# A change to a kernel

A Trainium2 kernel in Tile. Each change is traced through the code before it is run; then its result is given, and at the end why.

## The inputs

From the reference program:

~~~python
kernel_name = 'mk_adj_preln_d2_adj_512_f85b59'
def setup_inputs(seed: int = 0):
    np.random.seed(seed)
    _w = jnp.asarray
    def _rec_inputs():
        import jax
        import jax.numpy as jnp
        _gk = jax.random.key(seed)
        x = -0.0003929 + 0.9999 * jax.random.normal(jax.random.fold_in(_gk, 1), (128, 128, 512), jnp.float32)
        _w = (1.0 + jnp.arange(128, dtype=jnp.float32)) ** -0.5
        _w = _w / _w.mean()
        _pij = jnp.clip(0.0625 * _w[:, None] * _w[None, :], 0.0, 1.0)
        _a = jax.random.uniform(jax.random.fold_in(_gk, 2), (128, 128)) < _pij
        _a = jnp.logical_or(_a, jnp.swapaxes(_a, -1, -2))
        _a = jnp.logical_or(_a, jnp.eye(128, dtype=bool))
        _af = _a.astype(jnp.float32)
        _af = _af * jax.random.uniform(jax.random.fold_in(_gk, 3), (128, 128), jnp.float32, 0.05, 1)
        adj = _af
        return x, adj
    x, adj = _rec_inputs()
    def _L0_gnn_setup():
        import jax, jax.numpy as jnp
        import numpy as np
        B, N, F_IN, F_OUT = (16, 2048, 512, 512)
        key = jax.random.key(seed)
        k1, k2, k3 = jax.random.split(key, 3)
        x = jax.random.normal(k1, (B, N, F_IN), dtype=jnp.float32)
        adj = jax.random.uniform(k2, (N, N), dtype=jnp.float32)
        bound = np.sqrt(6.0 / F_OUT)
        weight = jax.random.uniform(k3, (F_IN, F_OUT), dtype=jnp.float32, minval=-bound, maxval=bound)
        bias = jnp.zeros((F_OUT,), dtype=jnp.float32)
        return {'x': x, 'adj': adj, 'weight': weight, 'bias': bias}
    _L0_gnn_all = _L0_gnn_setup()
    _L0_gnn_in = {k: v for k, v in _L0_gnn_all.items() if k in ('weight', 'bias', )}
    del _L0_gnn_all
    def _L1_gnn_setup():
        import jax, jax.numpy as jnp
        import numpy as np
        B, N, D, H = (4, 2048, 512, 8)
        HD = D // H
        key = jax.random.key(seed)
        ks = jax.random.split(key, 10)
        x = jax.random.normal(ks[0], (B, N, D), dtype=jnp.float32)
        adj = (jax.random.uniform(ks[1], (N, N)) < 0.1).astype(jnp.float32)
        s = 1.0 / np.sqrt(D)
        Wq = jax.random.normal(ks[2], (D, D), dtype=jnp.float32) * s
        Wk = jax.random.normal(ks[3], (D, D), dtype=jnp.float32) * s
        Wv = jax.random.normal(ks[4], (D, D), dtype=jnp.float32) * s
        Wo = jax.random.normal(ks[5], (D, D), dtype=jnp.float32) * s
        bq = jnp.zeros((D,), jnp.float32)
        bk = jnp.zeros((D,), jnp.float32)
        bv = jnp.zeros((D,), jnp.float32)
        bo = jnp.zeros((D,), jnp.float32)
        return {'x': x, 'adj': adj, 'Wq': Wq, 'bq': bq, 'Wk': Wk, 'bk': bk, 'Wv': Wv, 'bv': bv, 'Wo': Wo, 'bo': bo}
    _L1_gnn_all = _L1_gnn_setup()
    _L1_gnn_in = {k: v for k, v in _L1_gnn_all.items() if k in ('Wq', 'bq', 'Wk', 'bk', 'Wv', 'bv', 'Wo', 'bo', )}
    del _L1_gnn_all
    return {
        "x": x,
        "adj": adj,
        "L0_gnn_weight": _L0_gnn_in["weight"],
        "L0_gnn_bias": _L0_gnn_in["bias"],
        "L1_gnn_Wq": _L1_gnn_in["Wq"],
        "L1_gnn_bq": _L1_gnn_in["bq"],
        "L1_gnn_Wk": _L1_gnn_in["Wk"],
        "L1_gnn_bk": _L1_gnn_in["bk"],
        "L1_gnn_Wv": _L1_gnn_in["Wv"],
        "L1_gnn_bv": _L1_gnn_in["bv"],
        "L1_gnn_Wo": _L1_gnn_in["Wo"],
        "L1_gnn_bo": _L1_gnn_in["bo"],
    }
~~~

## The kernel

This version passes the check below.

~~~python
from contextlib import ExitStack
import concourse.bass as bass
import concourse.tile as tile
from concourse import mybir
from concourse.masks import make_identity
from concourse._compat import with_exitstack
F32 = mybir.dt.float32
AF = mybir.ActivationFunctionType
ALU = mybir.AluOpType
AX = mybir.AxisListType
EPS = 1e-5
NEG = 1e9
A11, A12, S1, A22, S2, S3, S4 = range(7)
W11, W21, W22, T1, T2, T3, T4 = range(7)
PRODUCTS = ((A11, W11), (A12, W21), (S1, T1), (S2, T2), (A22, T4), (S3, T3), (S4, W22))
@with_exitstack
def kernel_body(
    ctx: ExitStack,
    tc: tile.TileContext,
    x: bass.AP,
    adj: bass.AP,
    w0: bass.AP,
    b0: bass.AP,
    wq: bass.AP,
    bq: bass.AP,
    wk: bass.AP,
    bk: bass.AP,
    wv: bass.AP,
    bv: bass.AP,
    wo: bass.AP,
    bo: bass.AP,
    out: bass.AP,
):
    nc = tc.nc
    B, N, D = x.shape
    P = 128
    H = 8
    HD = D // H
    NC = D // P
    GB = 4
    NG = B // GB
    SCALE = HD ** -0.5
    const = ctx.enter_context(tc.tile_pool(name="const", bufs=1))
    xp = ctx.enter_context(tc.tile_pool(name="xp", bufs=8))
    hp = ctx.enter_context(tc.tile_pool(name="hp", bufs=3))
    op = ctx.enter_context(tc.tile_pool(name="op", bufs=1))
    qp = ctx.enter_context(tc.tile_pool(name="qp", bufs=1))
    ap = ctx.enter_context(tc.tile_pool(name="ap", bufs=3))
    tp = ctx.enter_context(tc.tile_pool(name="tp", bufs=2))
    sp = ctx.enter_context(tc.tile_pool(name="sp", bufs=6))
    ps_c = ctx.enter_context(tc.tile_pool(name="ps_c", bufs=4, space=bass.MemoryType.PSUM))
    ps_t = ctx.enter_context(tc.tile_pool(name="ps_t", bufs=2, space=bass.MemoryType.PSUM))
    ps_s = ctx.enter_context(tc.tile_pool(name="ps_s", bufs=1, space=bass.MemoryType.PSUM))
    def small_bank(name):
        return ps_t.tile([P, 512], F32, tag="bank", name=name)
    adj_sb = const.tile([P, N], F32, name="adj_sb")
    nc.sync.dma_start(adj_sb, adj)
    xts = {}
    def load_x(g):
        for half in range(2):
            t = xp.tile([P, 2, D], F32, tag="xt", name=f"xt_{g}_{half}")
            b = g * GB + 2 * half
            nc.sync.dma_start(t, x[b : b + 2].rearrange("b n f -> n b f"))
            xts[g, half] = t
    load_x(0)
    w_sb = {}
    w12 = {}
    def load_w(name, w):
        t = const.tile([P, 7, 2, 256], F32, name=f"w_{name}")
        u = hp.tile([P, 2, 256], F32, tag="h", name=f"w12_{name}")
        q = w.rearrange("(k c p) (o f) -> k o p c f", p=P, c=2, f=256)
        nc.scalar.dma_start(t[:, W11], q[0, 0])
        nc.scalar.dma_start(u, q[0, 1])
        nc.scalar.dma_start(t[:, W22], q[1, 1])
        nc.scalar.dma_start(t[:, W21], q[1, 0])
        w_sb[name], w12[name] = t, u
    def combine_w(name):
        t, u = w_sb[name], w12[name]
        nc.vector.tensor_tensor(t[:, T1], u, t[:, W11], ALU.subtract)
        nc.vector.tensor_tensor(t[:, T2], t[:, W22], t[:, T1], ALU.subtract)
        nc.vector.tensor_tensor(t[:, T3], t[:, W22], u, ALU.subtract)
        nc.vector.tensor_tensor(t[:, T4], t[:, W21], t[:, T2], ALU.subtract)
    def load_b(name, b):
        t = const.tile([P, D], F32, name=f"b_{name}")
        nc.scalar.dma_start(t, b.partition_broadcast(P))
        return t
    load_w("0", w0)
    b0_bc = load_b("0", b0)
    ident = const.tile([P, P], F32, name="ident")
    make_identity(nc, ident)
    mhalf = const.tile([P, 2], F32, name="mhalf")
    nc.vector.memset(mhalf, -0.5)
    deg = const.tile([P, 1], F32, name="deg")
    nc.vector.tensor_reduce(deg, adj_sb, AX.X, ALU.add)
    pos = const.tile([P, 1], F32, name="pos")
    nc.vector.tensor_scalar(pos, deg, 0.0, None, ALU.is_gt)
    degc = const.tile([P, 1], F32, name="degc")
    nc.vector.tensor_scalar(degc, deg, 1.1754944e-38, None, ALU.max)
    dis = const.tile([P, 1], F32, name="dis")
    nc.gpsimd.tensor_tensor(dis, degc, mhalf[:, 0:1], ALU.pow)
    disz = const.tile([P, 1], F32, name="disz")
    nc.vector.tensor_tensor(disz, dis, pos, ALU.mult)
    an = const.tile([P, N], F32, name="an")
    nc.vector.tensor_scalar(an, adj_sb, disz, None, ALU.mult)
    pt_an = small_bank("pt_an")
    nc.tensor.transpose(pt_an[:, :N], an, ident)
    ant = const.tile([P, N], F32, name="ant")
    nc.vector.tensor_scalar(ant, pt_an[:, :N], disz, None, ALU.mult)
    msk = const.tile([P, N], F32, name="msk")
    nc.vector.tensor_scalar(msk, adj_sb, 1.0, NEG, ALU.subtract, ALU.mult)
    combine_w("0")
    def norm_scale_shift(src, name):
        st = sp.tile([P, 2, 6], F32, tag="st", name=f"st_{name}")
        mv = sp.tile([P, 2, 2], F32, tag="mv", name=f"mv_{name}")
        for j in range(2):
            nc.vector.bn_stats(st[:, j, :], src[:, j, :])
            nc.vector.bn_aggr(mv[:, j, :], st[:, j, :])
        ve = sp.tile([P, 2], F32, tag="ve", name=f"ve_{name}")
        nc.vector.tensor_scalar(ve, mv[:, :, 1], EPS, None, ALU.add)
        rs = sp.tile([P, 2], F32, tag="rs", name=f"rs_{name}")
        nc.gpsimd.tensor_tensor(rs, ve, mhalf, ALU.pow)
        nb = sp.tile([P, 2], F32, tag="nb", name=f"nb_{name}")
        nc.vector.scalar_tensor_tensor(nb, mv[:, :, 0], -1.0, rs, ALU.mult, ALU.mult)
        return rs, nb
    def normalised(src, j, scale_shift, name):
        rs, nb = scale_shift
        h = hp.tile([P, D], F32, tag="h", name=name)
        nc.scalar.activation(h, src[:, j, :], AF.Relu, bias=nb[:, j : j + 1], scale=rs[:, j : j + 1])
        return h
    def add_bias(t, bias):
        nc.gpsimd.tensor_tensor(t, t, bias.unsqueeze(1).to_broadcast([P, 2, D]), ALU.add)
    def operands(name):
        return op.tile([P, 7, 2, 2, P], F32, tag=f"op_{name[0]}", name=f"op_{name}")
    def blocks_of(t, b):
        half, j = divmod(b, 2)
        return t[:, 2 * half : 2 * half + 2, :, j, :]
    def combine_a(t):
        nc.vector.tensor_tensor(t[:, S3], t[:, A11], t[:, S1], ALU.subtract)
        nc.vector.tensor_tensor(t[:, S1], t[:, S1], t[:, A22], ALU.add)
        nc.vector.tensor_tensor(t[:, S2], t[:, S1], t[:, A11], ALU.subtract)
        nc.vector.tensor_tensor(t[:, S4], t[:, A12], t[:, S2], ALU.subtract)
    def products(bank, a, w, n, first, weights_stay):
        i, k = PRODUCTS[n]
        for c in range(2):
            for r in range(2):
                if weights_stay:
                    lhsT, rhs = w[:, k, c, r * P : (r + 1) * P], a[:, i, c].rearrange("p j n -> p (j n)")
                else:
                    lhsT, rhs = a[:, i, c, r, :], w[:, k, c, :]
                nc.tensor.matmul(
                    bank[:, r, :],
                    lhsT,
                    rhs,
                    start=first and c == 0 and r == 0,
                    stop=True,
                    skip_group_check=True,
                )
    def projection(name, a, w, first_read, second_read, weights_stay):
        banks = {}
        def step(n):
            def bank(key):
                if key not in banks:
                    banks[key] = ps_c.tile([P, 2, 256], F32, tag="chain", name=f"c{key}_{name}")
                return banks[key]
            key = "abdacad"[n]
            fresh = key not in banks
            t = bank(key)
            products(t, a(), w_sb[w], n, fresh, weights_stay)
            if n == 0:
                first_read((0, 0), t)
            elif n == 1:
                second_read((0, 0), t)
            elif n == 2:
                first_read((1, 1), t)
            elif n == 3:
                first_read((0, 1), t)
            elif n == 4:
                first_read((1, 0), t)
            elif n == 5:
                second_read((1, 0), t)
                second_read((1, 1), t)
            else:
                second_read((0, 1), t)
        return [lambda n=n: step(n) for n in range(7)]
    scale1, op_a, op_h, op_o = {}, {}, {}, {}
    def ln1(g, half):
        scale1[g, half] = norm_scale_shift(xts[g, half], f"1_{g}_{half}")
    def gcn_mix(g, b):
        half, j = divmod(b, 2)
        if b == 0:
            op_a[g] = operands(f"a_{g}")
        h = normalised(xts[g, half], j, scale1[g, half], f"h_{g}_{b}")
        pa = small_bank(f"pa_{g}_{b}")
        for c in range(NC):
            nc.tensor.matmul(pa[:, c * P : (c + 1) * P], h[:, c * P : (c + 1) * P], ant, start=True, stop=True)
        nc.vector.tensor_copy(blocks_of(op_a[g], b), pa.rearrange("p (y c n) -> p y c n", y=2, c=2))
        if j == 1:
            add_bias(xts[g, half], b0_bc)
        if b == GB - 1:
            combine_a(op_a[g])
    def residual_reads(g):
        def read(block, bank):
            half, y = block
            t = xts[g, half][:, :, y * 256 : (y + 1) * 256]
            nc.vector.tensor_tensor(t, bank, t, ALU.add)
        return read
    def gcn_weight(g):
        read = residual_reads(g)
        return projection(f"w_{g}", lambda: op_a[g], "0", read, read, False)
    h2s = {}
    def ln2(g, half):
        t = xts[g, half]
        s = norm_scale_shift(t, f"2_{g}_{half}")
        h2s[g, half] = s
    def transpose_h(g, b):
        half, j = divmod(b, 2)
        if b == 0:
            op_h[g] = operands(f"h_{g}")
        h2 = normalised(xts[g, half], j, h2s[g, half], f"h2_{g}_{b}")
        pt = small_bank(f"pt_{g}_{b}")
        for c in range(NC):
            nc.tensor.transpose(pt[:, c * P : (c + 1) * P], h2[:, c * P : (c + 1) * P], ident)
        nc.scalar.copy(blocks_of(op_h[g], b), pt.rearrange("p (y c n) -> p y c n", y=2, c=2))
        if j == 1:
            add_bias(xts[g, half], bo_bc)
        if b == GB - 1:
            combine_a(op_h[g])
    qs, ks, vs = {}, {}, {}
    def qk(g, i):
        nm, store = (("q", qs), ("k", ks))[i]
        def region(block):
            half, y = block
            return store[g][:, 2 * y : 2 * y + 2, half * 256 : (half + 1) * 256]
        def first_read(block, bank):
            if g not in store:
                store[g] = qp.tile([P, NC, GB * P], F32, tag=nm, name=f"{nm}_{g}")
            dst = region(block)
            for r in range(2):
                oc = 2 * block[1] + r
                nc.scalar.activation(
                    dst[:, r, :], bank[:, r, :], AF.Identity, bias=bqk[:, i, oc : oc + 1], scale=1.0
                )
        def second_read(block, bank):
            dst = region(block)
            nc.vector.tensor_tensor(dst, bank, dst, ALU.add)
        return projection(f"{nm}_{g}", lambda: op_h[g], nm, first_read, second_read, True)
    def values(g):
        def region(block):
            half, y = block
            return vs[g][:, 2 * half : 2 * half + 2, y * 256 : (y + 1) * 256]
        def first_read(block, bank):
            if g not in vs:
                vs[g] = qp.tile([P, GB, D], F32, tag="v", name=f"v_{g}")
            nc.scalar.copy(region(block), bank)
        def second_read(block, bank):
            dst = region(block)
            nc.vector.tensor_tensor(dst, bank, dst, ALU.add)
        return projection(f"v_{g}", lambda: op_h[g], "v", first_read, second_read, False)
    atts, aTs = {}, {}
    def scores(g, b):
        cols = slice(b * P, (b + 1) * P)
        pss = ps_s.tile([P, 2, NC, P], F32, tag="pss", name=f"pss_{g}_{b}")
        for c in range(NC):
            for p in range(2):
                rows = slice(p * HD, (p + 1) * HD)
                nc.tensor.matmul(pss[:, p, c, :], qs[g][rows, c, cols], ks[g][rows, c, cols], start=True, stop=True)
        att = ap.tile([P, H, P], F32, tag="att", name=f"att_{g}_{b}")
        nc.vector.scalar_tensor_tensor(
            att,
            pss.rearrange("q p c k -> q (p c) k"),
            SCALE,
            msk.unsqueeze(1).to_broadcast([P, H, P]),
            ALU.mult,
            ALU.add,
        )
        nmx = sp.tile([P, H], F32, tag="nmx", name=f"nmx_{g}_{b}")
        nc.vector.tensor_reduce(nmx, att, AX.X, ALU.max, negate=True)
        sm = sp.tile([P, H], F32, tag="sm", name=f"sm_{g}_{b}")
        for h in range(H):
            nc.scalar.activation(
                att[:, h, :], att[:, h, :], AF.Exp, bias=nmx[:, h : h + 1], scale=1.0, accum_out=sm[:, h : h + 1]
            )
        rsm = sp.tile([P, H], F32, tag="rsm", name=f"rsm_{g}_{b}")
        nc.vector.reciprocal(rsm, sm)
        nc.gpsimd.tensor_tensor(att, att, rsm.unsqueeze(2).to_broadcast([P, H, P]), ALU.mult)
        atts[g, b] = att
    def transpose_att(g, b):
        att = atts.pop((g, b))
        aT = tp.tile([P, H, P], F32, tag="aT", name=f"aT_{g}_{b}")
        for p in range(2):
            pt = small_bank(f"paT_{g}_{b}_{p}")
            for c in range(NC):
                nc.tensor.transpose(pt[:, c * P : (c + 1) * P], att[:, p * NC + c, :], ident)
            dst = aT[:, p * NC : (p + 1) * NC, :].rearrange("k c q -> k (c q)")
            if p == 0:
                nc.scalar.copy(dst, pt)
            else:
                nc.vector.tensor_copy(dst, pt)
        aTs[g, b] = aT
    def attend(g, b):
        if b == 0:
            op_o[g] = operands(f"o_{g}")
        aT = aTs.pop((g, b))
        po = small_bank(f"po_{g}_{b}")
        for c in range(NC):
            for p in range(2):
                h = 2 * c + p
                nc.tensor.matmul(
                    po[p * HD : (p + 1) * HD, c * P : (c + 1) * P],
                    vs[g][:, b, h * HD : (h + 1) * HD],
                    aT[:, p * NC + c, :],
                    start=True,
                    stop=True,
                )
        nc.scalar.copy(blocks_of(op_o[g], b), po.rearrange("p (y c n) -> p y c n", y=2, c=2))
        if b == GB - 1:
            combine_a(op_o[g])
    def attention_out(g):
        read = residual_reads(g)
        return projection(f"y_{g}", lambda: op_o[g], "o", read, read, False)
    def store(g):
        for half in range(2):
            b = g * GB + 2 * half
            nc.sync.dma_start(out[b : b + 2].rearrange("b n f -> n b f"), xts.pop((g, half)))
    def small(t, place):
        n, a, p = t + 1, t, t - 1
        return {
            "W0": [(attend, p, 0)],
            "W1": [(transpose_h, a, 2)],
            "W2": [(transpose_att, p, 2)],
            "W3": [(transpose_h, a, 3)],
            "W4": [(attend, p, 1)],
            "W6": [(transpose_att, p, 3)],
            "Q0": [(attend, p, 2), (ln2, n, 0)],
            "Q1": [(ln2, n, 1), (ln1, n + 1, 0)],
            "Q2": [(ln1, n + 1, 1)],
            "Q3": [(attend, p, 3)],
            "K0": [(gcn_mix, n + 1, 0)],
            "K2": [(gcn_mix, n + 1, 1)],
            "K4": [(gcn_mix, n + 1, 2)],
            "K6": [(gcn_mix, n + 1, 3)],
            "V1": [(scores, a, 0)],
            "V5": [(scores, a, 1)],
            "Y1": [(transpose_att, a, 0)],
            "Y2": [(scores, a, 2)],
            "Y3": [(transpose_h, n, 0)],
            "Y5": [(transpose_att, a, 1), (transpose_h, n, 1)],
            "Y6": [(scores, a, 3)],
        }.get(place, [])
    def steps(t, place):
        for f, g, *rest in small(t, place):
            if 0 <= g < NG:
                f(g, *rest)
    with tc.manual_schedule(engines={mybir.EngineType.PE}):
        ln1(0, 0)
        ln1(0, 1)
        for b in range(GB):
            gcn_mix(0, b)
        for name, w in (("q", wq), ("k", wk), ("v", wv), ("o", wo)):
            load_w(name, w)
            if name == "q":
                bqk = const.tile([P, 2, NC], F32, name="bqk")
                with nc.allow_non_contiguous_dma(reason="two bias vectors, once"):
                    nc.scalar.dma_start(bqk[:, 0, :], bq.rearrange("(c p) -> p c", p=P))
                    nc.scalar.dma_start(bqk[:, 1, :], bk.rearrange("(c p) -> p c", p=P))
            if name == "o":
                bo_bc = load_b("o", bo)
                bv_c = const.tile([P, NC], F32, name="bv_c")
                with nc.allow_non_contiguous_dma(reason="one bias vector, once"):
                    nc.scalar.dma_start(bv_c, bv.rearrange("(c p) -> p c", p=P))
                bvb = hp.tile([P, NC, P], F32, tag="h", name="bvb")
                nc.vector.tensor_copy(bvb, bv_c.unsqueeze(2).to_broadcast([P, NC, P]))
                pb = small_bank("pb")
                t, u = w_sb["o"], w12["o"]
                for y, rows in enumerate(((t[:, W11], t[:, W21]), (u, t[:, W22]))):
                    for c in range(NC):
                        nc.tensor.matmul(
                            pb[:, y * 256 : (y + 1) * 256],
                            bvb[:, c, :],
                            rows[c // 2][:, c % 2, :],
                            start=(c == 0),
                            stop=(c == NC - 1),
                        )
                nc.vector.tensor_tensor(bo_bc, pb, bo_bc, ALU.add)
            combine_w(name)
        for t in range(-1, NG + 1):
            if 0 <= t + 2 < NG:
                load_x(t + 2)
            for kind, g, seven in (
                ("W", t + 1, gcn_weight),
                ("Q", t, lambda g: qk(g, 0)),
                ("K", t, lambda g: qk(g, 1)),
                ("V", t, values),
                ("Y", t - 1, attention_out),
            ):
                dense = seven(g) if 0 <= g < NG else [None] * 7
                for n in range(7):
                    steps(t, f"{kind}{n}")
                    if dense[n] is not None:
                        dense[n]()
            if 0 <= t - 1 < NG:
                store(t - 1)
_INS = [
    "x",
    "adj",
    "L0_gnn_weight",
    "L0_gnn_bias",
    "L1_gnn_Wq",
    "L1_gnn_bq",
    "L1_gnn_Wk",
    "L1_gnn_bk",
    "L1_gnn_Wv",
    "L1_gnn_bv",
    "L1_gnn_Wo",
    "L1_gnn_bo",
]
_OUTS = [((128, 128, 512), "float32")]
def kernel(**inputs):
    import numpy as _np
    import concourse.bacc as _bacc
    import concourse.tile as _tile
    from concourse import mybir as _mybir
    from concourse.bass_utils import run_bass_kernel_spmd as _run
    nc = _bacc.Bacc("TRN2", target_bir_lowering=False, num_devices=1)
    arrays, args = {}, []
    for name in _INS:
        a = _np.ascontiguousarray(inputs[name])
        arrays[f"in_{name}_dram"] = a
        args.append(nc.dram_tensor(f"in_{name}_dram", a.shape, _mybir.dt.from_np(a.dtype), kind="ExternalInput").ap())
    for i, (shape, dtype) in enumerate(_OUTS):
        dt = _mybir.dt.from_np(_np.dtype(dtype))
        args.append(nc.dram_tensor(f"out_{i}_dram", shape, dt, kind="ExternalOutput").ap())
    with _tile.TileContext(nc) as tc:
        kernel_body(tc, *args)
    r = _run(nc, [arrays], core_ids=[0])
    got = tuple(r.results[0][f"out_{i}_dram"] for i in range(len(_OUTS)))
    return got[0]
~~~

## The check

Each version is built for the chip and then run in the instruction-level simulator with its race detector on. The run must end, and the outputs must be finite and agree with the reference within bounds. A version can fail by a data race, a semaphore race, a deadlock, NaN or inf, wrong values, a read of memory that it has not written, or a refusal by the build. The simulator fills memory that was never written with NaN and refuses most reads of bytes that still belong to an earlier tile. Tile gives a tile its slot at its first write; tiles of one tag take their slots in the order in which the code first writes them, while other ready work may be reordered; a deadlock over slots is found when the kernel is built.

## Change 1, to the kernel above

~~~diff
--- before.py
+++ after.py
@@ -62,53 +62,80 @@
             b = g * GB + 2 * half
             nc.sync.dma_start(t, x[b : b + 2].rearrange("b n f -> n b f"))
             xts[g, half] = t
+    w_sb, w12 = {}, {}
+    def load_w(name, w, spare):
+        t = const.tile([P, 7, 2, 256], F32, name=f"w_{name}")
+        q = w.rearrange("(k c p) (o f) -> k o p c f", p=P, c=2, f=256)
+        nc.sync.dma_start(t[:, W11], q[0, 0])
+        nc.sync.dma_start(t[:, W21], q[1, 0])
+        nc.sync.dma_start(spare, q[0, 1])
+        nc.sync.dma_start(t[:, W22], q[1, 1])
+        w_sb[name], w12[name] = t, spare
+    def load_b(name, b):
+        t = const.tile([P, D], F32, name=f"b_{name}")
+        nc.sync.dma_start(t, b.partition_broadcast(P))
+        return t
+    spare = [ap.tile([P, 2, 2, 256], F32, tag="att", name=f"w12_{i}") for i in range(3)]
     load_x(0)
-    w_sb = {}
-    w12 = {}
-    def load_w(name, w):
-        t = const.tile([P, 7, 2, 256], F32, name=f"w_{name}")
-        u = hp.tile([P, 2, 256], F32, tag="h", name=f"w12_{name}")
-        q = w.rearrange("(k c p) (o f) -> k o p c f", p=P, c=2, f=256)
-        nc.scalar.dma_start(t[:, W11], q[0, 0])
-        nc.scalar.dma_start(u, q[0, 1])
-        nc.scalar.dma_start(t[:, W22], q[1, 1])
-        nc.scalar.dma_start(t[:, W21], q[1, 0])
-        w_sb[name], w12[name] = t, u
+    load_w("0", w0, spare[0][:, 0])
+    b0_bc = load_b("0", b0)
+    load_x(1)
+    load_w("q", wq, spare[1][:, 0])
+    bqk = const.tile([P, 2, NC], F32, name="bqk")
+    with nc.allow_non_contiguous_dma(reason="two bias vectors, once"):
+        nc.sync.dma_start(bqk[:, 0, :], bq.rearrange("(c p) -> p c", p=P))
+        nc.sync.dma_start(bqk[:, 1, :], bk.rearrange("(c p) -> p c", p=P))
+    load_w("k", wk, spare[1][:, 1])
+    load_w("o", wo, spare[2][:, 0])
+    bo_bc = load_b("o", bo)
+    bv_c = const.tile([P, NC], F32, name="bv_c")
+    with nc.allow_non_contiguous_dma(reason="one bias vector, once"):
+        nc.sync.dma_start(bv_c, bv.rearrange("(c p) -> p c", p=P))
+    load_w("v", wv, spare[2][:, 1])
+    ident = const.tile([P, P], F32, name="ident")
+    mhalf = const.tile([P, 2], F32, name="mhalf")
+    ant = const.tile([P, N], F32, name="ant")
+    msk = const.tile([P, N], F32, name="msk")
+    def constants():
+        make_identity(nc, ident)
+        nc.vector.memset(mhalf, -0.5)
+        deg = const.tile([P, 1], F32, name="deg")
+        nc.vector.tensor_reduce(deg, adj_sb, AX.X, ALU.add)
+        degc = const.tile([P, 1], F32, name="degc")
+        nc.vector.tensor_scalar(degc, deg, 1.1754944e-38, None, ALU.max)
+        dis = const.tile([P, 1], F32, name="dis")
+        nc.gpsimd.tensor_tensor(dis, degc, mhalf[:, 0:1], ALU.pow)
+        pos = const.tile([P, 1], F32, name="pos")
+        nc.vector.tensor_scalar(pos, deg, 0.0, None, ALU.is_gt)
+        nc.vector.tensor_scalar(msk, adj_sb, 1.0, NEG, ALU.subtract, ALU.mult)
+        disz = const.tile([P, 1], F32, name="disz")
+        nc.vector.tensor_tensor(disz, dis, pos, ALU.mult)
+        an = const.tile([P, N], F32, name="an")
+        nc.vector.tensor_scalar(an, adj_sb, disz, None, ALU.mult)
+        pt_an = small_bank("pt_an")
+        nc.tensor.transpose(pt_an[:, :N], an, ident)
+        nc.vector.tensor_scalar(ant, pt_an[:, :N], disz, None, ALU.mult)
     def combine_w(name):
         t, u = w_sb[name], w12[name]
         nc.vector.tensor_tensor(t[:, T1], u, t[:, W11], ALU.subtract)
         nc.vector.tensor_tensor(t[:, T2], t[:, W22], t[:, T1], ALU.subtract)
+        nc.vector.tensor_tensor(t[:, T4], t[:, W21], t[:, T2], ALU.subtract)
         nc.vector.tensor_tensor(t[:, T3], t[:, W22], u, ALU.subtract)
-        nc.vector.tensor_tensor(t[:, T4], t[:, W21], t[:, T2], ALU.subtract)
-    def load_b(name, b):
-        t = const.tile([P, D], F32, name=f"b_{name}")
-        nc.scalar.dma_start(t, b.partition_broadcast(P))
-        return t
-    load_w("0", w0)
-    b0_bc = load_b("0", b0)
-    ident = const.tile([P, P], F32, name="ident")
-    make_identity(nc, ident)
-    mhalf = const.tile([P, 2], F32, name="mhalf")
-    nc.vector.memset(mhalf, -0.5)
-    deg = const.tile([P, 1], F32, name="deg")
-    nc.vector.tensor_reduce(deg, adj_sb, AX.X, ALU.add)
-    pos = const.tile([P, 1], F32, name="pos")
-    nc.vector.tensor_scalar(pos, deg, 0.0, None, ALU.is_gt)
-    degc = const.tile([P, 1], F32, name="degc")
-    nc.vector.tensor_scalar(degc, deg, 1.1754944e-38, None, ALU.max)
-    dis = const.tile([P, 1], F32, name="dis")
-    nc.gpsimd.tensor_tensor(dis, degc, mhalf[:, 0:1], ALU.pow)
-    disz = const.tile([P, 1], F32, name="disz")
-    nc.vector.tensor_tensor(disz, dis, pos, ALU.mult)
-    an = const.tile([P, N], F32, name="an")
-    nc.vector.tensor_scalar(an, adj_sb, disz, None, ALU.mult)
-    pt_an = small_bank("pt_an")
-    nc.tensor.transpose(pt_an[:, :N], an, ident)
-    ant = const.tile([P, N], F32, name="ant")
-    nc.vector.tensor_scalar(ant, pt_an[:, :N], disz, None, ALU.mult)
-    msk = const.tile([P, N], F32, name="msk")
-    nc.vector.tensor_scalar(msk, adj_sb, 1.0, NEG, ALU.subtract, ALU.mult)
-    combine_w("0")
+    def output_bias():
+        bvb = hp.tile([P, NC, P], F32, tag="h", name="bvb")
+        nc.vector.tensor_copy(bvb, bv_c.unsqueeze(2).to_broadcast([P, NC, P]))
+        pb = small_bank("pb")
+        t, u = w_sb["o"], w12["o"]
+        for y, rows in enumerate(((t[:, W11], t[:, W21]), (u, t[:, W22]))):
+            for c in range(NC):
+                nc.tensor.matmul(
+                    pb[:, y * 256 : (y + 1) * 256],
+                    bvb[:, c, :],
+                    rows[c // 2][:, c % 2, :],
+                    start=(c == 0),
+                    stop=(c == NC - 1),
+                )
+        nc.vector.tensor_tensor(bo_bc, pb, bo_bc, ALU.add)
     def norm_scale_shift(src, name):
         st = sp.tile([P, 2, 6], F32, tag="st", name=f"st_{name}")
         mv = sp.tile([P, 2, 2], F32, tag="mv", name=f"mv_{name}")
@@ -129,16 +156,16 @@
         return h
     def add_bias(t, bias):
         nc.gpsimd.tensor_tensor(t, t, bias.unsqueeze(1).to_broadcast([P, 2, D]), ALU.add)
-    def operands(name):
-        return op.tile([P, 7, 2, 2, P], F32, tag=f"op_{name[0]}", name=f"op_{name}")
+    def operands(tag, name):
+        return op.tile([P, 7, 2, 2, P], F32, tag=tag, name=name)
     def blocks_of(t, b):
         half, j = divmod(b, 2)
         return t[:, 2 * half : 2 * half + 2, :, j, :]
-    def combine_a(t):
-        nc.vector.tensor_tensor(t[:, S3], t[:, A11], t[:, S1], ALU.subtract)
-        nc.vector.tensor_tensor(t[:, S1], t[:, S1], t[:, A22], ALU.add)
-        nc.vector.tensor_tensor(t[:, S2], t[:, S1], t[:, A11], ALU.subtract)
-        nc.vector.tensor_tensor(t[:, S4], t[:, A12], t[:, S2], ALU.subtract)
+    def combine_a(engine, t):
+        engine.tensor_tensor(t[:, S3], t[:, A11], t[:, S1], ALU.subtract)
+        engine.tensor_tensor(t[:, S1], t[:, S1], t[:, A22], ALU.add)
+        engine.tensor_tensor(t[:, S2], t[:, S1], t[:, A11], ALU.subtract)
+        engine.tensor_tensor(t[:, S4], t[:, A12], t[:, S2], ALU.subtract)
     def products(bank, a, w, n, first, weights_stay):
         i, k = PRODUCTS[n]
         for c in range(2):
@@ -188,16 +215,16 @@
     def gcn_mix(g, b):
         half, j = divmod(b, 2)
         if b == 0:
-            op_a[g] = operands(f"a_{g}")
+            op_a[g] = operands("op_o" if g == 1 else "op_a", f"op_a_{g}")
         h = normalised(xts[g, half], j, scale1[g, half], f"h_{g}_{b}")
         pa = small_bank(f"pa_{g}_{b}")
         for c in range(NC):
             nc.tensor.matmul(pa[:, c * P : (c + 1) * P], h[:, c * P : (c + 1) * P], ant, start=True, stop=True)
-        nc.vector.tensor_copy(blocks_of(op_a[g], b), pa.rearrange("p (y c n) -> p y c n", y=2, c=2))
+        nc.scalar.copy(blocks_of(op_a[g], b), pa.rearrange("p (y c n) -> p y c n", y=2, c=2))
         if j == 1:
             add_bias(xts[g, half], b0_bc)
         if b == GB - 1:
-            combine_a(op_a[g])
+            combine_a(nc.vector if g < 2 else nc.gpsimd, op_a[g])
     def residual_reads(g):
         def read(block, bank):
             half, y = block
@@ -215,7 +242,7 @@
     def transpose_h(g, b):
         half, j = divmod(b, 2)
         if b == 0:
-            op_h[g] = operands(f"h_{g}")
+            op_h[g] = operands("op_h", f"op_h_{g}")
         h2 = normalised(xts[g, half], j, h2s[g, half], f"h2_{g}_{b}")
         pt = small_bank(f"pt_{g}_{b}")
         for c in range(NC):
@@ -224,7 +251,7 @@
         if j == 1:
             add_bias(xts[g, half], bo_bc)
         if b == GB - 1:
-            combine_a(op_h[g])
+            combine_a(nc.vector, op_h[g])
     qs, ks, vs = {}, {}, {}
     def qk(g, i):
         nm, store = (("q", qs), ("k", ks))[i]
@@ -297,9 +324,12 @@
             else:
                 nc.vector.tensor_copy(dst, pt)
         aTs[g, b] = aT
-    def attend(g, b):
+    def attend(g, b0):
+        for b in (b0, b0 + 1):
+            attend_one(g, b)
+    def attend_one(g, b):
         if b == 0:
-            op_o[g] = operands(f"o_{g}")
+            op_o[g] = operands("op_o", f"op_o_{g}")
         aT = aTs.pop((g, b))
         po = small_bank(f"po_{g}_{b}")
         for c in range(NC):
@@ -314,90 +344,84 @@
                 )
         nc.scalar.copy(blocks_of(op_o[g], b), po.rearrange("p (y c n) -> p y c n", y=2, c=2))
         if b == GB - 1:
-            combine_a(op_o[g])
+            combine_a(nc.vector if g == NG - 1 else nc.gpsimd, op_o[g])
     def attention_out(g):
         read = residual_reads(g)
         return projection(f"y_{g}", lambda: op_o[g], "o", read, read, False)
     def store(g):
-        for half in range(2):
+        for half in (1, 0):
             b = g * GB + 2 * half
             nc.sync.dma_start(out[b : b + 2].rearrange("b n f -> n b f"), xts.pop((g, half)))
-    def small(t, place):
-        n, a, p = t + 1, t, t - 1
-        return {
-            "W0": [(attend, p, 0)],
-            "W1": [(transpose_h, a, 2)],
-            "W2": [(transpose_att, p, 2)],
-            "W3": [(transpose_h, a, 3)],
-            "W4": [(attend, p, 1)],
-            "W6": [(transpose_att, p, 3)],
-            "Q0": [(attend, p, 2), (ln2, n, 0)],
-            "Q1": [(ln2, n, 1), (ln1, n + 1, 0)],
-            "Q2": [(ln1, n + 1, 1)],
-            "Q3": [(attend, p, 3)],
-            "K0": [(gcn_mix, n + 1, 0)],
-            "K2": [(gcn_mix, n + 1, 1)],
-            "K4": [(gcn_mix, n + 1, 2)],
-            "K6": [(gcn_mix, n + 1, 3)],
-            "V1": [(scores, a, 0)],
-            "V5": [(scores, a, 1)],
-            "Y1": [(transpose_att, a, 0)],
-            "Y2": [(scores, a, 2)],
-            "Y3": [(transpose_h, n, 0)],
-            "Y5": [(transpose_att, a, 1), (transpose_h, n, 1)],
-            "Y6": [(scores, a, 3)],
-        }.get(place, [])
+    plan = {}
+    def at(slot, place, f, *args):
+        plan.setdefault((slot, place), []).append((f, *args))
+    for g in range(NG):
+        last = g == NG - 1
+        if g == 1:
+            for half in range(2):
+                at(-1, "W0", ln1, g, half)
+            for b in range(GB):
+                at(-1, ("W1", "W2", "W4", "W5")[b], gcn_mix, g, b)
+        elif g > 1:
+            at(g - 2, "Q1", ln1, g, 0)
+            at(g - 2, "Q2", ln1, g, 1)
+            for b in range(GB):
+                at(g - 2, ("K0", "K2", "K4", "K6")[b], gcn_mix, g, b)
+        at(g - 1, "Q0", ln2, g, 0)
+        at(g - 1, "Q0", ln2, g, 1)
+        for b in range(GB):
+            at(*((g, ("W3", "W4", "W5", "W6")[b]) if g == 0 else (g - (b < 2), ("Y2", "Y4", "W0", "W3")[b])), transpose_h, g, b)
+        for b in range(GB):
+            if b == 3 and not last:
+                at(g + 1, "W2", scores, g, b)
+                at(g + 1, "W2", attend, g, 0)
+                at(g + 1, "V0", attend, g, 2)
+            else:
+                at(g, ("V0", "V3", "V5", "Y2")[b] if last else ("V0", "V5", "Y3")[b], scores, g, b)
+        if last:
+            for b in range(3):
+                at(g, ("Y1", "Y3", "Y6")[b], transpose_att, g, b)
+            at(g, "Y5", attend, g, 0)
+            at(g + 1, "W0", transpose_att, g, 3)
+            at(g + 1, "W0", attend, g, 2)
+        else:
+            for b in range(GB):
+                at(g + b // 2, ("Y1", "Y5", "W4", "Q3")[b], transpose_att, g, b)
     def steps(t, place):
-        for f, g, *rest in small(t, place):
-            if 0 <= g < NG:
-                f(g, *rest)
+        for f, *args in plan.get((t, place), ()):
+            f(*args)
     with tc.manual_schedule(engines={mybir.EngineType.PE}):
-        ln1(0, 0)
-        ln1(0, 1)
-        for b in range(GB):
-            gcn_mix(0, b)
-        for name, w in (("q", wq), ("k", wk), ("v", wv), ("o", wo)):
-            load_w(name, w)
-            if name == "q":
-                bqk = const.tile([P, 2, NC], F32, name="bqk")
-                with nc.allow_non_contiguous_dma(reason="two bias vectors, once"):
-                    nc.scalar.dma_start(bqk[:, 0, :], bq.rearrange("(c p) -> p c", p=P))
-                    nc.scalar.dma_start(bqk[:, 1, :], bk.rearrange("(c p) -> p c", p=P))
-            if name == "o":
-                bo_bc = load_b("o", bo)
-                bv_c = const.tile([P, NC], F32, name="bv_c")
-                with nc.allow_non_contiguous_dma(reason="one bias vector, once"):
-                    nc.scalar.dma_start(bv_c, bv.rearrange("(c p) -> p c", p=P))
-                bvb = hp.tile([P, NC, P], F32, tag="h", name="bvb")
-                nc.vector.tensor_copy(bvb, bv_c.unsqueeze(2).to_broadcast([P, NC, P]))
-                pb = small_bank("pb")
-                t, u = w_sb["o"], w12["o"]
-                for y, rows in enumerate(((t[:, W11], t[:, W21]), (u, t[:, W22]))):
-                    for c in range(NC):
-                        nc.tensor.matmul(
-                            pb[:, y * 256 : (y + 1) * 256],
-                            bvb[:, c, :],
-                            rows[c // 2][:, c % 2, :],
-                            start=(c == 0),
-                            stop=(c == NC - 1),
-                        )
-                nc.vector.tensor_tensor(bo_bc, pb, bo_bc, ALU.add)
-            combine_w(name)
+        with tc.manual_schedule(
+            engines={mybir.EngineType.DVE, mybir.EngineType.Activation, mybir.EngineType.Pool}
+        ):
+            constants()
+            ln1(0, 0)
+            gcn_mix(0, 0)
+            gcn_mix(0, 1)
+            ln1(0, 1)
+            combine_w("0")
+            gcn_mix(0, 2)
+            gcn_mix(0, 3)
         for t in range(-1, NG + 1):
-            if 0 <= t + 2 < NG:
+            if 2 <= t + 2 < NG:
                 load_x(t + 2)
-            for kind, g, seven in (
+            for kind, g, dense_of in (
                 ("W", t + 1, gcn_weight),
                 ("Q", t, lambda g: qk(g, 0)),
                 ("K", t, lambda g: qk(g, 1)),
                 ("V", t, values),
                 ("Y", t - 1, attention_out),
             ):
-                dense = seven(g) if 0 <= g < NG else [None] * 7
+                dense = dense_of(g) if 0 <= g < NG else [None] * 7
                 for n in range(7):
                     steps(t, f"{kind}{n}")
                     if dense[n] is not None:
                         dense[n]()
+                if (t, kind) == (-1, "W"):
+                    combine_w("q")
+                    output_bias()
+                    for name in "kvo":
+                        combine_w(name)
             if 0 <= t - 1 < NG:
                 store(t - 1)
 _INS = [
~~~

### Trace

1. The diff, hunk by hunk.
   - Loads: all move to `nc.sync`. `w12` leaves `hp` tag `h` for three `spare` tiles in pool `ap`, tag `att`. `load_x(1)` and every weight load come before the loop.
   - `constants()` gathers the adjacency work; `combine_w` swaps T3 and T4; `output_bias()` is split out.
   - `operands(tag, name)`: `op_a[1]` takes tag `op_o`. `combine_a` gets an engine argument.
   - `gcn_mix` evacuates on the scalar engine instead of the vector engine.
   - `transpose_h` changes only its `operands` and `combine_a` calls.
   - `attend(g, b0)` now does two blocks. `store` goes half 1 first.
   - `small` becomes `plan`, with separate placements for g = 0, 1 and the last g.
   - The prologue nests a second `manual_schedule`; the weight combines follow W of t=-1.

2. Do the spares fit tag `att`? `[P, 2, 2, 256]` F32 is 4096 bytes per partition, equal to att's `[P, H, P]`, and `ap` has `bufs=3`. Their first writes run spare 0, 1, 2. Each view `spare[i][:, j]` is `[P, 2, 256]`, the shape of the old `u`. Their last reads are `combine_w("0")`, `combine_w("q")`/`("k")`, and `combine_w("v")`/`("o")`, all traced before the end of W at t=-1. The first att tile is written at (0, V0). The slots come free in time.

3. Who writes each name before it is read? `ident`, `mhalf`, `ant` and `msk` are written in `constants()`, ahead of `ln1(0, 0)`. `adj_sb` is loaded before that. `bo_bc` is loaded, then finished in `output_bias()` after (-1, W); its first reader is `transpose_h(0, 1)` at (0, W4). T4 reads W21 and T2, both present, so swapping it with T3 changes no value. The parameter `b0` in `attend` hides the kernel's `b0` only locally, after `load_b("0", b0)`.

4. New operands: `combine_a(nc.gpsimd, ...)` touches only SBUF tiles; the Trainium skill (PSUM page) bars GpSimd from PSUM, which is not involved here. `nc.scalar.copy` from `pa` reads PSUM into SBUF fp32, which ScalarE may do.

5. `xp` has 8 slots. Groups 0 and 1 load up front, group 2 at t=0, group 3 at t=1 (8 tiles). Group 4 at t=2 needs group 0, stored at the end of t=1. Closed by `if 0 <= t - 1 < NG: store(t - 1)`.

6. `qp` has one slot per tag. Is `q_g` read after `q_{g+1}` is first written? For g < 31, `scores(g, 3)` is at (g+1, W2), before Q0 of g+1. `vs[g]` is last read by `attend(g, 2)` at (g+1, V0); `steps` runs before `dense[0]`, which first writes `v_{g+1}`. This order holds.

7. `tp` has two aT slots. Middle trip, g=10: aT 0 at (10, Y1), aT 1 at (10, Y5), both consumed at (11, W2); aT 2 at (11, W4), aT 3 at (11, Q3), both consumed at (11, V0). Two are live at most. Last trip, g=31: (31, Y1) and (31, Y3), consumed at (31, Y5); then (31, Y6) and (32, W0), consumed there. It holds.

8. The att tiles in a middle trip: written at V0, V5, Y3 and next W2; transposed at Y1, Y5, next W4 and next Q3. At most two are live. For g=31: V0, V3, V5, then the Y1 transpose, then `scores` at Y2. Three at most. In `sp` the rs/nb tags hold about four live tiles against 6.

9. `op_h`, one slot: `transpose_h(g, 0)` at (g-1, Y2) follows the last read of `op_h[g-1]` in V of g-1. `op_a`: tile 2 is written at (0, K0), after `op_a_0` was read in W of t=-1. `op_a_1` under tag `op_o` is read in W of t=0, before `op_o_0` is written at (1, W2).

10. `op_o`, one slot, middle trip: `attention_out(g-1)` reads `op_o[g-1]` in Y of t=g; `attend(g, 0)` writes `op_o[g]` at (g+1, W2), later. Good for g < 31. The last group differs: `at(g, "Y5", attend, g, 0)`, so `op_o[31]` is first written at (31, Y5). In that same Y phase `("Y", t - 1, attention_out)` runs `attention_out(30)`, and `dense[5]` (S3) and `dense[6]` (S4) of it still read `op_o[30]`.

11. Is that only a delay, or a cycle? `op` has `bufs=1`, so the first write of `op_o[31]`, `nc.scalar.copy(blocks_of(op_o[g], b), ...)` for b=0, must wait until `op_o[30]` is released. That needs the matmuls of `dense[6]`. The attend matmuls themselves only write `po` and can run. If nothing on the tensor queue before `dense[6]` needed that copy, it would resolve.

12. The tensor queue is held to program order by `tc.manual_schedule(engines={mybir.EngineType.PE})`. From Y5 at t=31 it reads: `po_31_0` matmuls, `po_31_1` matmuls, `dense[5]`, then at Y6 `steps` runs `transpose_att(31, 2)`, then `dense[6]`. `small_bank` is tag `bank` in `ps_t` with `bufs=2`:
    - `po_31_0` holds one slot until its scalar copy into `op_o[31]`.
    - `po_31_1` holds the other until its copy into the same tile.
    - `paT_31_2_0` needs a third, so its transposes wait for one of those copies.
    - The copies wait for the release of `op_o[30]`, which waits for `dense[6]`.
    - `dense[6]` stands behind the `paT_31_2_0` transposes on the tensor queue.

    That is a closed cycle. `dense[5]` is harmless, since it uses only `ps_c` banks.

13. Could another order break the cycle? Tag `bank` is served in code order, so `paT_31_2_0` cannot precede the `po` tiles. Reordering on the scalar engine does not help: both copies need `op_o[31]`'s slot. No path moves `dense[6]` forward while the tensor engine keeps program order. The passing code avoids this shape: its first attend of a group is at W0, after the Y that read the previous `op_o`.

14. The rest, briefly. The prologue's three-engine order follows the code, and each read there has its producer earlier: `ln1(0, 1)` precedes `gcn_mix(0, 2)`, and `combine_w("0")` precedes W0. `store` with half 1 first pops the right keys. The tail at (32, W0) does transpose 3, then `attend(31, 2)` with two banks after the `paT` copies, and `op_o[31]` is already held, so nothing further would stick.

15. Weighing: space, legality and values show no fault. The cycle at (31, Y5)–(31, Y6) among the single `op_o` slot, the two `bank` slots and the tensor queue's fixed order is independent of timing. It would be met while slots are allotted at build, before any value is computed. The forecast is a deadlock.

Verdict before the run: it deadlocks (chance of passing: 4 in 100).

### Result

The version deadlocked.

~~~text
DeadlockException: Deadlock detected!
Tile op_o_31_17343 (needed by I-17353, InstTensorCopy from kernel.py::345) is waiting for a slot of tag 'op_o' of pool 'op' (bufs=1); all of that tag's slots are held by op_o_30_16973.
Tile paT_31_2_0_17371 (needed by I-17372, InstMatmult from kernel.py::320) is waiting for a slot of tag 'bank' of pool 'ps_t' (bufs=2); all of that tag's slots are held by po_31_0_17344, po_31_1_17354.
If the tiles on a line above must be live at the same time, raise bufs= for their tag or give some of them another tag.
  line 457, in kernel: with _tile.TileContext(nc) as tc:
~~~

## Trying a fix

Steps 10 to 12 found this: `op_o_31` waits for `op_o_30` in `op` (bufs=1), and `paT_31_2_0` waits for `po_31_0` and `po_31_1` in `ps_t` (bufs=2). The early attend at (31, Y5) needs operand space independent of `op_o_30`; tag `op_a` is idle by then.

~~~diff
--- before.py
+++ after.py
@@ -330,5 +330,5 @@
     def attend_one(g, b):
         if b == 0:
-            op_o[g] = operands("op_o", f"op_o_{g}")
+            op_o[g] = operands("op_a" if g == NG - 1 else "op_o", f"op_o_{g}")
         aT = aTs.pop((g, b))
         po = small_bank(f"po_{g}_{b}")
~~~

The last `op_a` tile, `op_a_31`, is last read in W of t=30, so `op_o_31` gets its slot without waiting for `dense[6]`. Both `po` copies can then release their banks before `paT_31_2_0`. Tiles under both tags have the same shape, so space is unchanged. aT and `bank` needs in the tail recount cleanly. The remaining risk is a race or a value fault that the deadlock hid, which seems small. Chance of passing: 88 in 100.

The patched version passed the check.

The pass confirms that separate operand space for group 31 removes the deadlock and that no race or value fault lay behind it in the simulator; the patched version was not run on a chip. It cures the fault for the check and keeps the early attend, giving up nothing of the change. Another place, untested, is the plan: `attend` of blocks 0 and 1 at (32, W0), with `transpose_att(31, 2)` after it.

## Why change 1 failed

The rule comes from the code and the message: a bank tile cannot be released while its evacuation waits for a slot whose last reader stands later on the same ordered queue, behind an instruction that needs a bank while every bank slot is held in this way. In the kernel before the change, `attend(p, 0)` stood at W0, after the Y phase that read the previous `op_o`.

On a chip. The build stops while the instructions are being ordered, so no program exists and nothing reaches a chip.

The trace in hindsight. Steps 10 to 12 decided it. The message confirms the slot counts and the tiles that hold the slots; the place of the attend and the fixed tensor order are read from the printed code.

Step 2 is wrong in "all traced before the end of W at t=-1": the combines of q, k, v and o stand after `dense[6]` of W, as step 1 says. They still come before the first att tile at (0, V0), so its conclusion holds.

The pass of the patched version settles the doubts on `xp`, `qp`, `tp` and the spares for the simulator.

To carry over. When a change places the first write of a tile ahead of the last reads of the earlier tile whose slot it must take, check whether an instruction that stands before those reads on their ordered queue needs a slot that is freed only once that write has run. Here the write is a PSUM evacuation and the queue is the tensor engine's, but any full tag and any ordered queue can close the same cycle.
